# A change to a kernel

A Trainium2 kernel in raw Bass. Each change is traced through the code before it is run; then its result is given, and at the end why.

## The inputs

From the reference program:

~~~python
kernel_name = 'mk_seq_postln_d4_jaxref_r8_59cc02'
~~~

The reference program's inputs, by name, type and shape:

~~~text
L0_attn_x: float32 [4, 512, 512]
L0_attn_Win: float32 [64, 512]
L0_attn_bin: float32 [64]
L0_attn_ln1_w: float32 [4, 64]
L0_attn_ln1_b: float32 [4, 64]
L0_attn_phz_re: float32 [4, 64]
L0_attn_phz_im: float32 [4, 64]
L0_attn_lc_re: float32 [4, 64]
L0_attn_lc_im: float32 [4, 64]
L0_attn_sc_lin: float32 [4, 64]
L0_attn_ln2_w: float32 [4, 64]
L0_attn_ln2_b: float32 [4, 64]
L0_attn_W1: float32 [4, 256, 64]
L0_attn_b1: float32 [4, 256]
L0_attn_W2: float32 [4, 64, 256]
L0_attn_b2: float32 [4, 64]
L0_attn_lnl_w: float32 [64]
L0_attn_lnl_b: float32 [64]
L0_attn_Wout: float32 [512, 64]
L0_attn_bout: float32 [512]
L0_ffn_weight_scales: float32 [512, 32]
L0_ffn_weight_q: int32 [512, 512]
L1_attn_w_qkv: float32 [768, 512]
L1_attn_b_qkv: float32 [768]
L1_attn_w_dense: float32 [512, 512]
L1_attn_b_dense: float32 [512]
L1_ffn_w12: float32 [1024, 512]
L1_ffn_b12: float32 [1024]
L1_ffn_w3: float32 [512, 512]
L1_ffn_b3: float32 [512]
L2_attn_w_qkv: float32 [512, 768]
L2_attn_w_o: float32 [512, 512]
L2_ffn_W_base: float32 [512, 512]
L2_ffn_b_base: float32 [512]
L2_ffn_W_gate: float32 [8, 512]
L2_ffn_A: float32 [8, 16, 512]
L2_ffn_B: float32 [8, 512, 16]
L3_attn_Wq: float32 [512, 512]
L3_attn_Wk: float32 [512, 128]
L3_attn_Wv: float32 [512, 128]
L3_attn_Wo: float32 [512, 512]
L3_ffn_ln_w: float32 [512]
L3_ffn_gate_w: float32 [1792, 512]
L3_ffn_up_w: float32 [1792, 512]
L3_ffn_down_w: float32 [512, 1792]
~~~

## The kernel

This version passes the check below. Parts that the changes do not touch are left out, as marked.

~~~python
from collections import deque
from contextlib import ExitStack
import numpy as np
import concourse.bass as bass
from concourse import mybir
ALU = mybir.AluOpType
ACT = mybir.ActivationFunctionType
AX = mybir.AxisListType
F32 = mybir.dt.float32
BF16 = mybir.dt.bfloat16
I32 = mybir.dt.int32
U32 = mybir.dt.uint32
P = 128
NB = 4
S = 512
D = 512
TJ = S // P
DC = D // P
# ... lines 19 to 22 left out
GQ = NH // NKV
# ... lines 24 to 26 left out
QKV = QK + P
FF3 = 1792
MASKED = -1e30
NIT = 3 * NB
UNITS = 11
# ... lines 32 to 37 stand in the diff
SROWS = KROWS + 3
class Stage:
    def __init__(self, kind, per, base, order, follows):
        self.kind, self.per, self.base, self.order = kind, per, dict(base), order
        self.at_m = {key: n for n, key in enumerate(order)}
# ... lines 43 to 48 left out
M_FFN = [("xt", c) for c in range(DC)] + [("y", j) for j in range(TJ)]
M_BY_ACT = ("xt",)
NL = 4
# ... lines 52 to 59 left out
EXP_UNITS = ([(0, [h], 512) for h in range(4)] + [(1, [h], 384) for h in range(4)]
# ... lines 61 to 63 left out
CHUNKS = (CH - 1, 0, 1, 2, 3)
def attn_of(n):
    return n // NB + 1
def side_work(n):
# ... lines 68 to 74 left out
    before, after = n - 1, n + 1
# ... lines 76 to 80 left out
    if before >= 0:
        first = first[:-len(CHUNKS)] if after < NIT else []
        rest = [[(0.45, ("chunk", after, c))] for c in CHUNKS] if after < NIT else [[]] * len(CHUNKS)
# ... lines 84 to 98 left out
    return sorted(dealt, key=lambda d: d[0])
# ... lines 100 to 144 left out
def experts_work(n):
    items = [(0.45, ("xt", "f", n, c)) for c in range(DC)] + [(0, ("resid", "f", n))]
# ... lines 147 to 151 left out
        items += [(0.86, ("base", n, j, c)) for c in range(DC + 1)] + [(0, ("y", "f", n, j))]
    return items + [(0, ("ln", "f", n)), (0.5, ("gap",)), (0, ("lnx", "f", n))]
def normed(tag, n):
# ... lines 155 to 161 stand in the diff
def pieces(kind, k):
    if kind == "max":
        q, heads, w = max_unit(k[1] % UNITS)
        n = len(heads)
        last = [("DVE", "split", k[:1], 900)] if k[1] == 2 * UNITS - 1 else []
        return [("PE", "max", k, columns(n * (P + w), 0.43)), ("DVE", "negmax", k, 190 + columns(n * w, 1.05))] + last
    if kind == "shift":
        return [("PE", "shift", k, 300), ("DVE", "sh", k, 450)]
    if kind == "shio":
        return [("SP", "shift_out", k, 700), ("SP", "shift_in", k, 700)]
    if kind == "exp":
        key, heads, w = EXP_UNITS[k[1]]
# ... lines 174 to 176 left out
    if kind == "pv":
        return [("PE", "pv", k, 300 + columns(((512 + 384), (256 + 128))[k[1]], 1.68))]
    if kind == "ot":
        return [("ACT", "ot", k, ROWS_ACT)]
    if kind == "turn":
        return [("PE", "turn", k, TURN), ("DVE", "ctxt", k, 750)]
    if kind == "ct":
        return [("PE", "ct", k, TURN), ("ACT", "ct", k, ROWS_ACT)]
    if kind in ("dense", "gate", "up", "down"):
        return [("PE", kind, k, columns(512, 1.68))]
    if kind == "base":
        return [("PE", kind, k, columns(512, 1.68))]
    if kind == "proj":
        return [("PE", kind, k, columns((512, 256)[k[2]], 1.68))]
# ... lines 191 to 197 stand in the diff
                    ("ACT", "tab_tanh", (), 1600), ("DVE", "tab_c", (), 1850)]
        late = [("ACT", "lower", (), 1050)] if k[0] == 9 else []
        if k[0] > 6:
            return [("ACT", "tab_p", k, (1150, 1550, 1500)[k[0] - 7]), ("DVE", "tab_d", k, (1900, 2300, 900)[k[0] - 7])] + late
        return [("DVE", "tab_d", k, 1400 + columns(2 ** (k[0] - 1) * 4, 8))]
    if kind == "hln":
        return [("DVE", "hs", k, 1350), ("POOL", "hr", k, 1350), ("ACT", "hx", k, 1640)]
    if kind == "th":
        return [("PE", "th", k, TURN), ("ACT", "ut", k, 700)]
# ... lines 207 to 217 stand in the diff
        return [("PE", "qm", k, 880), ("ACT", "y16", k, ROWS_ACT)]
    if kind in ("sel", "begin", "half_bias"):
        return [("DVE", kind, (), {"sel": 1000, "begin": 3000, "half_bias": 250}[kind])]
    if kind == "decode":
        return [("ACT", "sign", k, 1150), ("POOL", "signed", k, 1260), ("DVE", "mag", k, 750), ("ACT", "steps", k, 1150),
                ("DVE", "decode", k, 2200)]
    if kind == "y":
        return [("DVE", "summed", k, 1500)]
    if kind == "ln":
        return [("DVE", "stats", k, 1250), ("POOL", "rstd", k, 2200 if k[0] in "lq" else 1050)]
    if kind == "lnx":
        return [("ACT", "nx", k, 2600) if k[0] in "lq" else ("DVE", "xn", k, 2800)]
# ... lines 230 to 259 left out
def order_of(engine, name, k):
    n = k[0] if k else None
    if name in ("inx", "qx") and engine == "ACT":
        before = [("inh_full" if name == "inx" else "qm_full", (n - 1,) + (() if name == "inx" else (TJ - 1,)))]
        return [(name + "_full", k)] + (before if n and k[1] == 0 else [])
    if name == "inx":
# ... lines 266 to 273 stand in the diff
        return [({"tab_pow": "tab_a", "tab_b": "tab_pow", "tab_tanh": "tab_b", "tab_c": "tab_tanh"}[name], ())]
    if name == "tab_d":
# ... lines 276 to 282 stand in the diff
        return [("hr", k)]
    if name == "th":
        return [("hx", k)]
    if name == "ut":
# ... lines 287 to 291 left out
    if name == "mod":
        return [("ut", k + (0,)), ("tab_d", (9,)), ("lower", ())]
    if name == "hm":
        return [("mod", k), ("sel", ())]
    if name == "sel":
        return [("x_in", (1,))]
    if name == "begin":
# ... lines 299 to 314 stand in the diff
        return [("nx", ("l", n))]
    if name == "qm":
# ... lines 317 to 323 stand in the diff
        return [("sign", k)]
    if name == "steps":
        return [("mag", k), ("tab_d", (9,))]
    if name == "decode":
        return [("steps", k), ("signed", k)]
    if name in HELD_BY and engine != "PE" and HELD_BY[name] == name:
        n = k[1] if name == "xt" else k[0]
    if name == "max":
        return [("keys", (n,)), ("queries", (2 * n + k[1] // UNITS,))]
    if name == "negmax":
# ... lines 334 to 381 left out
    if name in ("added", "filled"):
        before = (n, k[1] - 1) if k[1] else (n - 1, TJ - 1)
        late = [("turned", before)] if k[2] == 0 and before[0] >= 0 else []
        return [("proj_full", k)] + late + ([("pv_full", (8 * n - 9, 1))] if k[2] and k[1] == 0 and n >= 2 else [])
    if name == "turned":
        before = (n, k[1] - 1) if k[1] else (n - 1, TJ - 1)
# ... lines 388 to 464 left out
class Flow:
    def __init__(self):
        self.plan = []
        self.count, self.counts = {}, {}
        self.bank, self.bank_before = {}, {}
# ... lines 470 to 489 left out
        for engine in ("PE", "DVE", "ACT", "POOL"):
            for name, k in self.order[engine]:
                for sem_, key in signals(engine, name, k):
                    self.counts[sem_] = self.counts.get(sem_, 0) + 1
                    self.count[sem_, key] = self.counts[sem_]
    def try_out(self):
        todo = {e: {} for e in self.order}
        left = 0
        for at, (kind, *k) in enumerate(self.plan):
            for engine, name, key, ns in pieces(kind, tuple(k)):
                todo[engine].setdefault(name, deque()).append((at, key, ns))
                left += 1
        ended = {("load_proj", (1,)): 0, ("load_rope", (1,)): 0, ("codes_in", ()): 30000,
                 ("out_in", ()): 36000}
        for b in range(NB):
            ended["x_in", (b,)] = 8000 + 5000 * b
        free = dict.fromkeys(todo, 0)
        held = {}
        known = {}
        while left:
            best = None
            for engine, queues in todo.items():
                found = []
                low = min((q[0][0] for name, q in queues.items() if q and name not in AHEAD), default=0)
                for name, q in queues.items():
                    if not q or (engine == "PE" and name not in AHEAD and q[0][0] > low + LOOK):
                        continue
                    at, key, ns = q[0]
                    begin = known.get((engine, name, key))
                    if begin is None:
                        begin = 0
                        for end in self.needs(engine, name, key):
# ... lines 522 to 524 left out
                            begin = max(begin, ended[end])
                        if begin is None:
                            continue
# ... lines 528 to 534 stand in the diff
                    found.append((begin, at, name, key, ns, bank))
                if found:
                    first = min(f[0] for f in found)
                    pick = min((f for f in found if f[0] <= first), key=lambda f: f[1])
                    if best is None or pick[0] < best[1][0]:
                        best = engine, pick
            assert best, ("stuck", {e: {n: q[0] for n, q in qs.items() if q} for e, qs in todo.items()})
            engine, (begin, at, name, key, ns, bank) = best
            todo[engine][name].popleft()
            left -= 1
            self.order[engine].append((name, key))
            if bank is not None:
                unit = self.unit(name, key)
# ... lines 548 to 579 left out
    def needs(self, engine, name, k):
        out = order_of(engine, name, k)
        if out is None:
# ... lines 583 to 592 left out
            elif name == "hi":
                before = self.slot_before.get(k)
                out = [("chunk_full", k)] + ([("cw", before)] if before else [])
            elif name == "rest":
                before = self.slot_before.get(k)
# ... lines 598 to 603 left out
        assert out is not None, (engine, name, k)
        return out
    @staticmethod
    def unit(name, k):
        if name == "proj":
            return name, k[:3]
        if name in ("dense", "gate", "up", "down", "base"):
            return name, k[:2]
        return name, k
    @staticmethod
    def released(unit):
        kind, k = unit
        if kind == "proj":
            return "filled" if attn_of(k[0]) > 1 else "added", k
        if kind in ("dense", "down", "base", "last"):
            return "summed", ({"dense": "d", "last": "l"}.get(kind, "f"),) + k
        return HELD_BY[kind], k
    def xt_free(self, tag, n):
        use = self.xt_before[tag, n]
        if use is None:
            return "inh_full", (NB - 1,)
# ... lines 625 to 630 left out
        use = self.ct_before[kind, n]
        return "y_full", ("l", NB - 1, TJ - 1) if not use else ("d" if use[0] == "ct" else "f", use[1], TJ - 1)
    def emit_all(self):
        add = self.plan.append
# ... lines 635 to 702 left out
        kind = item[0]
# ... lines 704 to 731 left out
def program(nc, ins, out, kinds):
# ... lines 733 to 741 left out
    with ExitStack() as ctx:
        def sb(name, shape, dt):
            return ctx.enter_context(nc.sbuf_tensor(name, shape, dt))
        def flat_sem(name):
            return ctx.enter_context(nc.semaphore(name))
        ps = ctx.enter_context(nc.psum_tensor("ps", [P, 8, 512], F32))
# ... lines 748 to 751 left out
        weights = {k: flat_sem("w_" + k) for k in ("attn1", "in", "tables", "layers", "out", "fp4", "ffn1", "experts", "ffn3")}
# ... lines 753 to 758 left out
        made = {n: flat_sem("f_" + n) for n in sorted(flow.counts)}
        links = flat_sem("links")
# ... lines 761 to 769 left out
        xt = sb("xt", [P, DC, S], F32)
# ... lines 771 to 775 left out
        ident = sb("ident", [P, P], F32)
# ... lines 777 to 783 left out
        ct = big2[:, DC * (QKV + D):].rearrange("p (c n) -> p c n", c=DC)
        ht1 = ct
        wf = sb("wf", [P, 12 * D], F32)
# ... lines 787 to 797 left out
        rest = sb("rest", [P, 2, S], F32)
# ... lines 799 to 801 left out
        ctxt = sb("ctxt", [P, TJ, D], F32)
# ... lines 803 to 807 left out
        probs = big1[:, 7680:12800]
        qp = big1[:, 12800:14336].bitcast(BF16).rearrange("p (k s t) -> p k s t", k=2, s=3)
        negmax = sb("negmax", [P, 2, TJ, 8], F32)
        shr = sb("shr", [P, TJ, 8], F32)
        shp = sb("shp", [P, 2, TJ, 3, 8], BF16)
        sh = sb("sh", [P, 2, S], BF16)
# ... lines 814 to 839 left out
        flat_wd = big2[:, DC * QKV:DC * (QKV + D)]
        wq = flat_wd[:, 0:1024].bitcast(BF16).rearrange("p (c n) -> p c n", c=DC)
        xt16 = flat_wd[:, 1024:2048].bitcast(BF16).rearrange("p (c t) -> p c t", c=DC)
# ... lines 843 to 849 stand in the diff
        binb = wf[:, 3840:3904]
        lw = wf[:, 4096:4096 + NL * 391].rearrange("p (l n) -> p l n", l=NL)
        b2 = wf[:, 4096 + NL * 391:4096 + NL * 455].rearrange("p (l n) -> p l n", l=NL)
        flat_ct = big2[:, DC * (QKV + D):]
        hf = [big1[:, 8192 + 512 * q:8704 + 512 * q] for q in range(3)] + [flat_ct[:, 0:512]]
        u = [big1[:, 9728:10240]] + [flat_ct[:, 512 * q:512 * q + 512] for q in range(1, NB)]
        hn = [f.rearrange("p (j k d) -> p j k d", k=2, d=64) for f in hf]
        e2 = sb("e2", [P, 64], F32)
        steps_at = sb("steps_at", [P, 3], F32)
        sel2 = sb("sel2", [P, NL, 64], F32)
        hstat = sb("hstat", [P, NB, TJ, 6], F32)
# ... lines 861 to 870 left out
        def wait_made(engine, name, *key):
            engine.wait_ge(made[name], flow.count[name, key])
        def bank_of(kind, *k):
            return ps[:, flow.bank[kind, k], :]
# ... lines 875 to 878 left out
        def probs_of(i):
            key, heads, w = EXP_UNITS[i]
# ... lines 881 to 884 left out
        def _(sp):
            xin = ins["x"].rearrange("b (j p) d -> p (b j) d", p=P)
            def load(kind, *pairs):
                for dst, src in pairs:
                    sp.dma_start(dst, src).then_inc(weights[kind], 16)
# ... lines 890 to 898 left out
            def load_dense(A):
                if A > 1:
                    wait_made(sp, "y_full", "d", NB * (A - 1) - 1, TJ - 1)
                else:
                    wait_made(sp, "qm_full", NB - 1, TJ - 1)
# ... lines 904 to 909 left out
            def load_ffn1():
                wait_made(sp, "summed", "q", NB - 1, TJ - 1)
# ... lines 912 to 923 left out
            def parts_to_dram(n, c):
# ... lines 925 to 928 left out
                if c == CH - 1:
                    to = scr_k[n % 2]
                    for part, lo, hi in ((0, 0, 3), (1, 3, 5), (2, 5, 6)):
                        sp.dma_start(to[lo:hi].rearrange("s p t -> p s t"),
                                     qp[:, slot, part:part + 1, :].broadcast_to((P, hi - lo, S))).then_inc(parts_out[slot], 16)
# ... lines 934 to 956 left out
            def shift_to_dram(p):
                wait_made(sp, "sh", p)
                if p >= 2:
                    sp.wait_ge(shift_in[(p - 2) % 3], 16 * ((p - 2) // 3 + 1))
                sp.dma_start(scr_shift[p % 2], sh[0:24, p % 2, :]).then_inc(shift_out, 16)
# ... lines 962 to 996 left out
            sp.dma_start(ident[:], ins["ident"]).then_inc(start, 16)
# ... lines 998 to 1034 left out
        def _(pe):
# ... lines 1036 to 1043 left out
            def turn_x(st, b):
# ... lines 1045 to 1047 left out
                for c in range(DC):
                    m_wait(st, b, c)
                    for j in range(TJ):
                        mm = pe.transpose(mbank(c)[:, j * P:(j + 1) * P], xa[:, j, c * P:(c + 1) * P], ident[:])
                    mm.then_inc(sem["m_full"], 1)
            def gated(st, tiles, gate, up, ht, down):
                with pe.Fori(0, NB) as b:
                    turn_x(st, b)
                    pe.wait_ge(sem["m_act"], st.at("m_act", b, DC))
                    for m in range(tiles):
# ... lines 1058 to 1060 left out
                        for k, w in enumerate((gate, up)):
                            for c in range(DC):
                                mm = pe.matmul(ps[:, 2 * (m % 2) + k, :], w(c, m), xt[:, c, :],
                                               start=(c == 0), stop=(c == DC - 1))
                        mm.then_inc(sem["s_full"], 1)
                    pe.wait_ge(sem["s_dve"], st.at("s_dve", b, tiles))
                    for j in range(TJ):
                        m_wait(st, b, DC + j)
                        for m in range(tiles):
                            mm = pe.matmul(mbank(j), ht[:, m, j * P:(j + 1) * P], down(m),
                                           start=(m == 0), stop=(m == tiles - 1))
                        mm.then_inc(sem["m_full"], 1)
            def bank_for(kind, *k):
                before = flow.bank_before.get((kind, k))
                if before:
                    name, key = flow.released(before)
                    wait_made(pe, name, *key)
                return bank_of(kind, *k)
            def turn_tiles(bank, of):
                for j in range(TJ):
                    mm = pe.transpose(bank[:, j * P:(j + 1) * P], of(j), ident[:])
                return mm
            def turn_in(b, c):
                if c == 0:
                    pe.wait_ge(x_in[b], 16)
                bank = bank_for("inx", b, c)
                turn_tiles(bank, lambda j: x_rows(b, j)[:, c * P:(c + 1) * P]).then_inc(made["inx_full"], 1)
# ... lines 1088 to 1099 stand in the diff
                turn_tiles(bank, lambda j: hn[q][:, j].rearrange("p k d -> p (k d)")).then_inc(made["th_full"], 1)
# ... lines 1101 to 1110 stand in the diff
                pe.matmul(bank_for("f", l, q, k), lw[:, l, 7 + P * k:7 + P * (k + 1)], u[q], start=True, stop=True
# ... lines 1112 to 1124 stand in the diff
                wait_made(pe, "ut", NL, b, 0)
                pe.wait_ge(weights["out"], 48)
                pe.matmul(bank_for("last", b, j), u[b][:, j * P:(j + 1) * P], wout, start=True, stop=True
                          ).then_inc(made["y_full"], 1)
            def turn_rows16(b, c):
                wait_made(pe, "nx", "l", b)
                bank = bank_for("qx", b, c)
                turn_tiles(bank, lambda j: x_rows(b, j)[:, c * P:(c + 1) * P]).then_inc(made["qx_full"], 1)
            def four_bit_product(b, j):
                wait_made(pe, "qx", b, DC - 1)
                wait_made(pe, "decode", DC - 1)
                bank = bank_for("qm", b, j)
                for c in range(DC):
                    mm = pe.matmul(bank, xt16[:, c, j * P:(j + 1) * P], wq[:, c, :], start=(c == 0), stop=(c == DC - 1))
                mm.then_inc(made["qm_full"], 1)
            def max_scores(p, u):
# ... lines 1141 to 1152 left out
                for k, h in enumerate(heads):
                    mm = pe.matmul(bank[:, k, :], qt[0:KROWS, g % 6, h, q * P:(q + 1) * P], kt[0:KROWS, p % 3, g % 2, 0:w],
                                   start=False, stop=True, skip_group_check=True)
                mm.then_inc(made["max_full"], 1)
            def turn_shift(p):
                bank_for("shift", p)
                wait_made(pe, "split", p)
                for q in range(TJ):
                    mm = pe.transpose(bank16("shift", p)[0:24, q * P:(q + 1) * P],
                                      shp[:, p % 2, q].rearrange("p s h -> p (s h)"), identb)
                mm.then_inc(made["shift_full"], 1)
            def exp_scores(g, i):
                p = g // 2
                key, heads, w = EXP_UNITS[i]
# ... lines 1167 to 1172 left out
                for k, h in enumerate(heads):
                    mm = pe.matmul(bank[:, k, :], kt[0:SROWS, p % 3, g % 2, key * P:(key + 1) * P],
                                   qt[0:SROWS, g % 6, h, key * P:S], start=(k == 0), stop=True, skip_group_check=True)
                mm.then_inc(made["exp_full"], 1)
            def weigh(g, half_):
# ... lines 1178 to 1186 left out
                for key in (2 * half_, 2 * half_ + 1):
                    w = S - key * P
                    for h in range(GQ):
                        at = PROBS_AT[key] + h * w
                        mm = pe.matmul(ps[32 * h:32 * h + 32, 6 + g % 2, key * P:S], vs[:, n % 2, key, g % 8, :],
                                       probs[:, at:at + w], start=(key == 0), stop=(key == 3), skip_group_check=True)
                mm.then_inc(made["pv_full"], 1)
# ... lines 1194 to 1197 left out
            def turn_ct(n, c):
                wait_made(pe, "ctxt", 8 * n + 7)
                bank = bank_for("ct", n, c)
                turn_tiles(bank, lambda j: ctxt[:, j, c * P:(c + 1) * P]).then_inc(made["ct_full"], 1)
            def dense(n, j, c):
                if c == 0:
                    wait_made(pe, "ct", n, DC - 1)
                    pe.wait_ge(dense_in, 16 * attn_of(n))
                    bank_for("dense", n, j)
                mm = pe.matmul(bank_of("dense", n, j), ct[:, c, j * P:(j + 1) * P], wd[:, c, :],
                               start=(c == 0), stop=(c == DC - 1))
                if c == DC - 1:
                    mm.then_inc(made["y_full"], 1)
# ... lines 1211 to 1219 left out
            def project(n, j, half_, c):
                lo, hi = ((0, 512), (512, QKV))[half_]
                if c == 0:
                    wait_made(pe, "xt", "a", n, DC - 1)
                    pe.wait_ge(proj_in, 16 * attn_of(n))
                    bank_for("proj", n, j, half_)
                mm = pe.matmul(bank_of("proj", n, j, half_)[:, 0:hi - lo], xt[:, c, j * P:(j + 1) * P], wp[:, c, lo:hi],
                               start=(c == 0), stop=(c == DC - 1))
                if c == DC - 1:
                    mm.then_inc(made["proj_full"], 1)
# ... lines 1230 to 1233 left out
            def gate(n, m, c, at, kind, full):
                if c == 0:
                    wait_made(pe, "xt", "f", n, DC - 1)
                    pe.wait_ge(weights["ffn1"], 48)
                    bank_for(kind, n, m)
                mm = pe.matmul(bank_of(kind, n, m), wf1[:, c, at + m * P:at + (m + 1) * P], xt[:, c, :],
                               start=(c == 0), stop=(c == DC - 1))
                if c == DC - 1:
                    mm.then_inc(made[full], 1)
            def down(n, j, m):
# ... lines 1244 to 1246 left out
                mm = pe.matmul(bank_of("down", n, j), ht1[:, m, j * P:(j + 1) * P], wf1[:, m, 2 * D:3 * D],
                               start=(m == 0), stop=(m == DC - 1))
                if m == DC - 1:
                    mm.then_inc(made["y_full"], 1)
            def route(n, j):
                wait_made(pe, "xt", "f", n, DC - 1)
                pe.wait_ge(weights["experts"], 64)
                bank = bank_for("ag", n, j)
                for c in range(DC):
                    mm = pe.matmul(bank[:, 0:136], xt[:, c, j * P:(j + 1) * P], wb[:, c, D:648],
                                   start=(c == 0), stop=(c == DC - 1))
                mm.then_inc(made["ag_full"], 1)
            def turn_hw(n, j):
                wait_made(pe, "hw_in", n, j)
                bank = bank_for("hw", n, j)
                pe.transpose(bank[:, 0:P], hw[:, j, :], ident[:]).then_inc(made["hw_full"], 1)
            def experts_out(n, j, c):
# ... lines 1264 to 1269 left out
                pe.matmul(bank_of("base", n, j), hwt[:, j, :], wbt, start=False, stop=True).then_inc(made["y_full"], 1)
# ... lines 1271 to 1327 left out
            pe.wait_ge(weights["ffn3"], 32)
# ... lines 1329 to 1331 left out
        def _(act):
# ... lines 1333 to 1353 left out
            def gated_batch(st, b, tiles):
                xt_out(st, b, xt, lnw)
                for m in range(tiles):
                    act.wait_ge(sem["s_full"], st.at("s_full", b, m + 1))
                    act.wait_ge(sem["s_dve"], st.at("s_dve", b, max(0, m - 1)))
                    act.activation(g[m % 2], ps[:, 2 * (m % 2), :], ACT.Silu).then_inc(sem["s_act"], 1)
            def in_out(b, c):
                wait_made(act, "inx_full", b, c)
                if b and c == 0:
                    wait_made(act, "inh_full", b - 1)
                act.activation(xt[:, c, :], bank_of("inx", b, c), ACT.Copy).then_inc(made["inx"], 1)
            def decay():
                wait_made(act, "tab_b")
                act.activation(phz[:, 48:52], phz[:, 52:56], ACT.Tanh).then_inc(made["tab_tanh"], 1)
# ... lines 1368 to 1374 stand in the diff
                way = flow.norms.index((tag, n)) % 2
                wait_made(act, "rstd", tag, n)
                for j in range(TJ):
                    last = act.activation(x_rows(n, j), x_rows(n, j), ACT.Identity, bias=mv[:, way, 1, j:j + 1],
# ... lines 1379 to 1394 left out
            def signs(quarter):
                cols = slice(quarter * D, (quarter + 1) * D)
                if quarter == 0:
                    act.wait_ge(weights["fp4"], 80)
# ... lines 1399 to 1408 left out
            def turned_h(l, q, k):
                wait_made(act, "th_full", l, q, k)
                bank = bank_of("th", l, q, k)
                if l == NL:
                    act.wait_ge(weights["out"], 48)
                    act.activation(u[q], bank, ACT.Identity, bias=lnl[:, 1:2], scale=lnl[:, 0:1]
                                   ).then_inc(made["ut"], 1)
                    return
                act.wait_ge(weights["layers"], 96)
                if k == 0:
                    act.activation(u[q], bank, ACT.Silu, bias=lw[:, l, 1:2], scale=lw[:, l, 0:1]
                                   ).then_inc(made["ut"], 1)
                else:
                    act.activation(u[q], bank, ACT.Identity, bias=lw[:, l, 3:4], scale=lw[:, l, 2:3]
                                   ).then_inc(made["ut"], 1)
            def wide(l, q, k):
                wait_made(act, "f_full", l, q, k)
                act.activation(u[q] if k else hf[q], bank_of("f", l, q, k), ACT.Silu, bias=lw[:, l, 5 + k:6 + k]
                               ).then_inc(made["ft"], 1)
            def rows16(b, c):
                wait_made(act, "qx_full", b, c)
                if b and c == 0:
                    wait_made(act, "qm_full", b - 1, TJ - 1)
                act.activation(xt16[:, c, :], bank_of("qx", b, c), ACT.Copy).then_inc(made["qx"], 1)
            def round_product(b, j):
                wait_made(act, "qm_full", b, j)
# ... lines 1435 to 1441 stand in the diff
                key, heads, w = EXP_UNITS[i]
                if g:
                    wait_made(act, "pv_full", g - 1, key // 2)
                elif i == 0:
                    wait_made(act, "ut", NL, NB - 1, 0)
                wait_made(act, "exp_full", g, i)
                act.activation(probs_of(i), bank_of("exp", g, i)[:, 0:len(heads) * w], ACT.Exp,
                               scale=1.0 / 16 if attn_of(n) == 1 else 0.25).then_inc(made["probs"], 1)
            def out_heads(g):
# ... lines 1451 to 1453 left out
                act.activation(ots[:, g % 2], ps[:, 6 + g % 2, :], ACT.Copy).then_inc(made["ot"], 1)
            def ct_out(n, c):
# ... lines 1456 to 1459 left out
                act.activation(ct[:, c, :], bank_of("ct", n, c), ACT.Copy).then_inc(made["ct"], 1)
            def rows_out(tag, n, c):
# ... lines 1462 to 1465 left out
                act.activation(xt[:, c, :], bank_of("xt", tag, n, c), ACT.Copy).then_inc(made["xt"], 1)
            def fill(n, j, half_):
                wait_made(act, "proj_full", n, j, half_)
                bank = bank_of("proj", n, j, half_)
                if half_ == 0:
                    before = (n, j - 1) if j else (n - 1, TJ - 1)
                    if before[0] >= 0:
                        wait_made(act, "turned", *before)
# ... lines 1474 to 1480 left out
            def first_part(n, c):
# ... lines 1482 to 1485 left out
                act.activation(qp[:, slot, 0, :], bank_of("chunk", n, c), ACT.Copy).then_inc(made["hi"], 1)
            def second_part(n, c):
                wait_made(act, "rest", n, c)
                act.activation(qp[:, flow.slot[n, c], 1, :], rest[:, flow.slot[n, c], :], ACT.Copy).then_inc(made["mid"], 1)
# ... lines 1490 to 1504 left out
            def hw_out(n, j):
                wait_made(act, "hw_full", n, j)
                act.activation(hwt[:, j, :], bank_of("hw", n, j)[:, 0:P], ACT.Copy).then_inc(made["hw_out"], 1)
# ... lines 1508 to 1556 left out
            act.wait_ge(weights["ffn3"], 32)
            gated(ffn3, 14)
        @block.gpsimd
        def _(pool):
# ... lines 1561 to 1576 left out
            def flow_bias(tag, n):
                kind = "attn1" if tag == "d" else ("ffn1", "experts")[attn_of(n) - 1]
                pool.wait_ge(weights[kind], {"attn1": 32, "ffn1": 48, "experts": 64}[kind])
# ... lines 1580 to 1582 left out
            def last_bias(b, j):
                pool.wait_ge(weights["out"], 48)
                wait_made(pool, "inx_full", b, DC - 1)
                pool.tensor_tensor(x_rows(b, j), x_rows(b, j), bias_of["last"], ALU.add).then_inc(made["resl"], 1)
# ... lines 1587 to 1601 left out
            def cut(g, key):
                w = S - key * P
                wait_made(pool, "probs", g, KEY_ENDS[key])
# ... lines 1605 to 1638 left out
        def _(dve):
# ... lines 1640 to 1695 left out
            def tables_a():
                for k, value in enumerate((7.5, -8.0, -20.0)):
                    dve.memset(steps_at[:, k:k + 1], value)
                dve.wait_ge(weights["tables"], 32)
# ... lines 1700 to 1730 left out
            def tables_d(nth):
# ... lines 1732 to 1759 left out
                else:
                    wide = lambda w: w.unsqueeze(1).unsqueeze(3).broadcast_to((P, 2, NL, m))
                    dve.tensor_tensor(high, low, wide(r), ALU.mult)
                    step(dve.tensor_tensor(tmp[:, :, :, 0:m], low, wide(i), ALU.mult))
                    dve.tensor_tensor(high[:, 0], high[:, 0], tmp[:, 1, :, 0:m], ALU.subtract)
                    dve.tensor_tensor(high[:, 1], high[:, 1], tmp[:, 0, :, 0:m], ALU.add)
                    dve.wait_ge(scan_steps, squared)
# ... lines 1767 to 1790 stand in the diff
                then(last)
                dve.tensor_scalar(hsm[:, q, 0], hmv[:, q, :, 0], -1.0, None, ALU.mult)
                dve.tensor_scalar(hsm[:, q, 1], hmv[:, q, :, 1], EPS, None, ALU.add).then_inc(made["hs"], 1)
            def modulate(l, q):
                wait_made(dve, "ut", l, q, 0)
                wait_made(dve, "tab_d", 9)
                wait_made(dve, "lower")
                rho, init = phz[:, 48 + l:49 + l], phz[:, 56 + l:57 + l]
# ... lines 1799 to 1812 stand in the diff
                    norm(st, b, j, mbank(j))
                finish(st, b)
            def gated(st, n, ht):
# ... lines 1816 to 1837 left out
            def take_max(p, u):
                q, heads, w = max_unit(u % UNITS)
                h0 = GQ * (u // UNITS) + heads[0]
# ... lines 1841 to 1844 left out
                dve.tensor_reduce(negmax[:, p % 2, q, h0:h0 + n],
                                  bank_of("max", p, u)[:, 0:n * w].rearrange("p (h k) -> p h k", h=n),
                                  AX.X, ALU.max, negate=True).then_inc(made["negmax"], 1)
            def split_max(p):
                wait_made(dve, "negmax", p, 2 * UNITS - 1)
# ... lines 1850 to 1856 left out
            def take_shift(p):
# ... lines 1858 to 1860 left out
                dve.tensor_copy(sh[0:24, p % 2, :], bank16("shift", p)[0:24, 0:S]).then_inc(made["sh"], 1)
            def take_out(g):
# ... lines 1863 to 1866 left out
                if g:
                    wait_made(dve, "ctxt", g - 1)
# ... lines 1869 to 1871 left out
                dve.tensor_tensor(ctxt[:, :, at:at + GQ * HD].rearrange("p q (h d) -> p q h d", h=GQ),
                                  heads[:, :, :, 0:HD], rec[:].unsqueeze(3).broadcast_to((P, TJ, GQ, HD)), ALU.mult
                                  ).then_inc(made["ctxt"], 1)
            def take_product(tag, n, j):
                nth = flow.norms.index((tag, n))
                if tag == "q":
                    wait_made(dve, "y16", n, j)
# ... lines 1879 to 1889 left out
                dve.tensor_tensor(x_rows(n, j), added, x_rows(n, j), ALU.add).then_inc(made["summed"], 1)
                wait_made(dve, "summed", tag, n, j)
# ... lines 1892 to 1912 left out
            def fill(n, j, half_):
                wait_made(dve, "proj_full", n, j, half_)
                if n == 0 and j == 0:
                    dve.wait_ge(clearing, 2)
                    dve.wait_ge(weights["attn1"], 32)
# ... lines 1918 to 1927 left out
            def turn(n, j):
# ... lines 1929 to 1937 left out
                th = t2[:].rearrange("p (c w k) -> p c w k", w=2, k=64)
# ... lines 1939 to 1941 left out
                dve.tensor_tensor(th[:, :, 1, :], ah[:, :, 0, :], sin, ALU.mult).then_inc(made["turned"], 1)
            def combine(n, j):
# ... lines 1944 to 1948 left out
                th = t2[:].rearrange("p (c w k) -> p c w k", w=2, k=64)
# ... lines 1950 to 1952 left out
                dve.tensor_tensor(rh[:, :, 1, :], t1h[:, :, 1, :], th[:, :, 1, :], ALU.add).then_inc(made["rope"], 1)
            def first_rest(n, c):
                slot = flow.slot[n, c]
                wait_made(dve, "hi", n, c)
                before = flow.slot_before.get((n, c))
                if before:
                    wait_made(dve, "lo", *before)
                dve.tensor_tensor(rest[:, slot, :], bank_of("chunk", n, c), qp[:, slot, 0, :], ALU.subtract
                                  ).then_inc(made["rest"], 1)
# ... lines 1962 to 1971 left out
            def routed(n, j):
# ... lines 1973 to 1975 left out
                dve.tensor_copy(ag[:, j, :], bank_of("ag", n, j)[:, 0:136]).then_inc(made["agc"], 1)
# ... lines 1977 to 1980 left out
            def gating_logits(n):
                wait_made(dve, "agc", n, TJ - 1)
                dve.wait_ge(weights["experts"], 64)
# ... lines 1984 to 2018 left out
            def selections():
                dve.wait_ge(weights["layers"], 96)
# ... lines 2021 to 2033 left out
            def half_bias():
                dve.wait_ge(weights["ffn1"], 48)
                dve.tensor_scalar(bf1h[:], bf1[:, 0, :], 0.5, None, ALU.mult).then_inc(made["half_bias"], 1)
            def flow_vectors():
                for kind, k in flow.order["DVE"]:
# ... lines 2039 to 2045 left out
                        tables_d(*k)
                    elif kind == "mag":
# ... lines 2048 to 2063 stand in the diff
                        begin()
                    elif kind == "half_bias":
                        half_bias()
                    elif kind == "negmax":
# ... lines 2068 to 2070 left out
                    elif kind == "sh":
                        take_shift(*k)
                    elif kind == "ctxt":
                        take_out(*k)
                    elif kind == "summed":
# ... lines 2076 to 2182 left out
~~~

## The check

Each version is built for the chip and then run in the instruction-level simulator with its race detector on. The run must end, and the outputs must be finite and agree with the reference within bounds. A version can fail by a data race, a semaphore race, a deadlock, NaN or inf, wrong values, a read of memory that it has not written, or a refusal by the build. The simulator fills memory that was never written with NaN and refuses most reads of bytes that still belong to an earlier tile.

## Change 1, to the kernel above

~~~diff
--- before.py
+++ after.py
@@ -32,6 +32,7 @@
 LEAD = 12
 LAG = 3
 BANKS, MOST = (0, 1, 2, 3, 4, 5), (3, 3, 3, 6)
+NO_BANK = ("pv", "inh", "hm", "hd")
 FRONT = ("inx", "inh", "th", "hm", "f", "hd")
 AHEAD = FRONT + ("last", "qx", "qm")
 KROWS = 6 * HD
@@ -155,7 +156,7 @@
     return "nx" if tag in "lq" else "xn"
 LOOK = 40
 TURN, ROWS_ACT, ROWS_DVE = 450, 640, 730
-HELD_BY = {"inx": "inx", "inh": "h0", "th": "ut", "hm": "h1", "f": "ft", "hd": "h2", "qx": "qx", "qm": "y16", "max": "negmax", "exp": "probs", "shift": "sh", "turn": "ctxt", "ct": "ct", "xt": "xt", "chunk": "rest",
+HELD_BY = {"inx": "inx", "th": "ut", "f": "ft", "qx": "qx", "qm": "y16", "max": "negmax", "exp": "probs", "shift": "sh", "turn": "ctxt", "ct": "ct", "xt": "xt", "chunk": "rest",
            "ag": "agc", "hw": "hw_out", "gate": "zt", "up": "ht"}
 def columns(n, rate):
     return int(n * rate)
@@ -191,7 +192,7 @@
     if kind in ("inx", "qx"):
         return [("PE", kind, k, TURN), ("ACT", kind, k, ROWS_ACT)]
     if kind == "inh":
-        return [("PE", "inh", k, 3600), ("DVE", "h0", k, 450)]
+        return [("PE", "inh", k, 4100)]
     if kind == "tab":
         if k[0] == 0:
             return [("DVE", "tab_a", (), 2600), ("POOL", "tab_pow", (), 1050), ("DVE", "tab_b", (), 1200),
@@ -207,11 +208,11 @@
     if kind == "mod":
         return [("DVE", "mod", k, 3450)]
     if kind == "hm":
-        return [("PE", "hm", k, 900), ("DVE", "h1", k, 450)]
+        return [("PE", "hm", k, 900)]
     if kind == "f":
         return [("PE", "f", k, 870), ("ACT", "ft", k, 620)]
     if kind == "hd":
-        return [("PE", "hd", k, 2230), ("DVE", "h2", k, 450)]
+        return [("PE", "hd", k, 2230)]
     if kind == "last":
         return [("PE", "last", k, 870)]
     if kind == "qm":
@@ -266,8 +267,6 @@
         return [("x_in", (n,))]
     if name == "inh":
         return [("inx", (n, DC - 1))]
-    if name == "h0":
-        return [("inh_full", k)]
     if name == "tab_a":
         return []
     if name in ("tab_pow", "tab_b", "tab_tanh", "tab_c"):
@@ -276,7 +275,7 @@
         return [("tab_c", ())] if n == 1 else [("tab_p", k)] if n > 6 else [("tab_d", (n - 1,))]
     if name == "hs":
         q = k[1]
-        return [("h0", (q,)) if n == 0 and k[2] == 0 else ("h1", (n, q)) if k[2] else ("h2", (n - 1, q))]
+        return [("inh_full", (q,)) if n == 0 and k[2] == 0 else ("hm_full", (n, q)) if k[2] else ("hd_full", (n - 1, q))]
     if name == "hr":
         return [("hs", k)]
     if name == "hx":
@@ -299,16 +298,12 @@
         return [("decode", (DC - 1,))]
     if name == "half_bias":
         return [("load_ffn1", ())]
-    if name == "h1":
-        return [("hm_full", k)]
     if name == "f":
         return [("ut", (n, k[1], 1))]
     if name == "ft":
         return [("f_full", k)]
     if name == "hd":
-        return [("ft", k + (1,)), ("h1", k)]
-    if name == "h2":
-        return [("hd_full", k)]
+        return [("ft", k + (1,))]
     if name == "last":
         return [("ut", (NL, n, 0))] + ([("qm_full", (n - 1, TJ - 1))] if n else [])
     if name == "qx":
@@ -317,7 +312,7 @@
         return [("qx", (n, DC - 1)), ("decode", (DC - 1,))]
     if name == "y16":
         before = (n, k[1] - 2) if k[1] >= 2 else (n - 1, k[1] + 2)
-        return [("qm_full", k), ("summed", ("q",) + before) if before[0] >= 0 else ("h0", (NB - 1,))]
+        return [("qm_full", k), ("summed", ("q",) + before) if before[0] >= 0 else ("inh_full", (NB - 1,))]
     if name == "sign":
         return [("codes_in", ())]
     if name in ("mag", "signed"):
@@ -528,7 +523,7 @@
                         known[engine, name, key] = begin
                     begin = max(begin, free[engine])
                     bank = None
-                    if engine == "PE" and name != "pv" and self.unit(name, key) not in self.bank:
+                    if engine == "PE" and name not in NO_BANK and self.unit(name, key) not in self.bank:
                         bank, begin = self.room(held, ended, name, begin)
                         if bank is None:
                             continue
@@ -843,7 +838,7 @@
         tmp = big1[:, 6144:8192].rearrange("p (k l t) -> p k l t", k=2, l=NL)
         tab = big1[:, 12288:14336].rearrange("p (k l t) -> p k l t", k=2, l=NL)
         ta = wf[:, 0:2048].rearrange("p (l t) -> p l t", l=NL)
-        h = wf[:, 2048:3072].rearrange("p (q j d) -> p q j d", q=NB, d=64)
+        h = [ps[:, 6 + q // 2, 256 * (q % 2):256 * (q % 2) + 256].rearrange("p (j d) -> p j d", d=64) for q in range(NB)]
         wout = wf[:, 3072:3584]
         y16 = wf[:, 3584:4096].bitcast(BF16).rearrange("p (k n) -> p k n", k=2)
         win = wf[:, 3584:3840].rearrange("p (c n) -> p c n", c=DC)
@@ -1088,12 +1083,12 @@
             def project_in(b):
                 pe.wait_ge(weights["in"], 32)
                 wait_made(pe, "inx", b, DC - 1)
-                bank = bank_for("inh", b)
                 for j in range(TJ):
                     for c in range(DC):
-                        mm = pe.matmul(bank[:, j * 64:(j + 1) * 64], xt[:, c, j * P:(j + 1) * P], win[:, c, :],
-                                       start=(c == 0), stop=(c == DC - 1))
-                mm.then_inc(made["inh_full"], 1)
+                        pe.matmul(h[b][:, j], xt[:, c, j * P:(j + 1) * P], win[:, c, :], start=(c == 0), stop=False,
+                                  skip_group_check=True)
+                pe.matmul(h[b], ident[:], binb.unsqueeze(1).broadcast_to((P, TJ, 64)), start=False, stop=True,
+                          skip_group_check=True).then_inc(made["inh_full"], 1)
             def turn_h(l, q, k):
                 wait_made(pe, "hx", l, q, k)
                 bank = bank_for("th", l, q, k)
@@ -1101,10 +1096,9 @@
             def mix_out(l, q):
                 wait_made(pe, "mod", l, q)
                 wait_made(pe, "sel")
-                bank = bank_for("hm", l, q)
                 for j in range(TJ):
-                    mm = pe.matmul(bank[:, j * 64:(j + 1) * 64], u[q][:, j * P:(j + 1) * P], sel2[:, l, :],
-                                   start=True, stop=True)
+                    mm = pe.matmul(h[q][:, j], u[q][:, j * P:(j + 1) * P], sel2[:, l, :], start=False, stop=True,
+                                   skip_group_check=True)
                 mm.then_inc(made["hm_full"], 1)
             def widen(l, q, k):
                 wait_made(pe, "ut", l, q, 1)
@@ -1112,13 +1106,12 @@
                           ).then_inc(made["f_full"], 1)
             def narrow(l, q):
                 wait_made(pe, "ft", l, q, 1)
-                bank = bank_for("hd", l, q)
-                pe.matmul(bank[:, 0:256].rearrange("p (j d) -> p j d", d=64), ident[:],
-                          b2[:, l, :].unsqueeze(1).broadcast_to((P, TJ, 64)), start=True, stop=False, skip_group_check=True)
+                pe.matmul(h[q], ident[:], b2[:, l, :].unsqueeze(1).broadcast_to((P, TJ, 64)), start=False, stop=True,
+                          skip_group_check=True)
                 for j in range(TJ):
                     for k in range(2):
-                        mm = pe.matmul(bank[:, j * 64:(j + 1) * 64], (u[q] if k else hf[q])[:, j * P:(j + 1) * P],
-                                       lw[:, l, 263 + 64 * k:263 + 64 * (k + 1)], start=False, stop=(k == 1),
+                        mm = pe.matmul(h[q][:, j], (u[q] if k else hf[q])[:, j * P:(j + 1) * P],
+                                       lw[:, l, 263 + 64 * k:263 + 64 * (k + 1)], start=False, stop=True,
                                        skip_group_check=True)
                 mm.then_inc(made["hd_full"], 1)
             def project_out(b, j):
@@ -1368,7 +1361,7 @@
             def norm_h(l, q, k):
                 wait_made(act, "hr", l, q, k)
                 for j in range(TJ):
-                    last = act.activation(hn[q][:, j], h[:, q, j, :].unsqueeze(1).broadcast_to((P, 2, 64)), ACT.Identity,
+                    last = act.activation(hn[q][:, j], h[q][:, j].unsqueeze(1).broadcast_to((P, 2, 64)), ACT.Identity,
                                           bias=hsm[:, q, 3, j:j + 1], scale=hsm[:, q, 2, j:j + 1])
                 last.then_inc(made["hx"], 1)
             def flow_norm(tag, n):
@@ -1435,7 +1428,7 @@
                 if j >= 2 or b:
                     wait_made(act, "summed", "q", *((b, j - 2) if j >= 2 else (b - 1, j + 2)))
                 else:
-                    wait_made(act, "h0", NB - 1)
+                    wait_made(act, "inh_full", NB - 1)
                 act.activation(y16[:, j % 2, :], bank_of("qm", b, j), ACT.Copy).then_inc(made["y16"], 1)
             def weights_of(g, i):
                 n = g // 8
@@ -1767,24 +1760,15 @@
                 dve.tensor_tensor(r2, c[4], c[5], ALU.subtract)
                 dve.tensor_scalar(c[1], c[0], -2.0, None, ALU.mult)
                 dve.tensor_scalar(i2, c[0], 2.0, None, ALU.mult).then_inc(made["tab_d"], 1)
-            def wide_h(bank):
-                return bank[:, 0:256].rearrange("p (j d) -> p j d", j=TJ)
-            def take_in(b):
-                dve.wait_ge(weights["in"], 32)
-                wait_made(dve, "inh_full", b)
-                dve.tensor_tensor(h[:, b], wide_h(bank_of("inh", b)), binb.unsqueeze(1).broadcast_to((P, TJ, 64)), ALU.add
-                                  ).then_inc(made["h0"], 1)
             def h_stats(l, q, k):
                 if k:
-                    wait_made(dve, "h1", l, q)
+                    wait_made(dve, "hm_full", l, q)
                 elif l:
-                    wait_made(dve, "h2", l - 1, q)
+                    wait_made(dve, "hd_full", l - 1, q)
                 else:
-                    wait_made(dve, "h0", q)
-                if l or k:
-                    wait_made(dve, "hx", l - 1 + k, q, 1 - k)
+                    wait_made(dve, "inh_full", q)
                 for j in range(TJ):
-                    last = dve.bn_stats(hstat[:, q, j, :], h[:, q, j, :])
+                    last = dve.bn_stats(hstat[:, q, j, :], h[q][:, j])
                 then(last)
                 for j in range(TJ):
                     last = dve.bn_aggr(hmv[:, q, j, :], hstat[:, q, j, :])
@@ -1799,14 +1783,6 @@
                 then(dve.tensor_tensor(u[q], u[q], ta[:, l, :], ALU.mult))
                 then(dve.tensor_tensor_scan(u[q], rho.broadcast_to((P, S)), u[q], init, ALU.mult, ALU.add))
                 dve.tensor_tensor(u[q], u[q], ta[:, l, :], ALU.mult).then_inc(made["mod"], 1)
-            def add_mixed(l, q):
-                wait_made(dve, "hm_full", l, q)
-                wait_made(dve, "hx", l, q, 0)
-                dve.tensor_tensor(h[:, q], h[:, q], wide_h(bank_of("hm", l, q)), ALU.add).then_inc(made["h1"], 1)
-            def add_narrow(l, q):
-                wait_made(dve, "hd_full", l, q)
-                wait_made(dve, "hx", l, q, 1)
-                dve.tensor_tensor(h[:, q], h[:, q], wide_h(bank_of("hd", l, q)), ALU.add).then_inc(made["h2"], 1)
             def tiles(st, b):
                 for j in range(TJ):
                     dve.wait_ge(sem["m_full"], st.at("m_full", b, st.per["m_full"] - TJ + j + 1))
@@ -2048,16 +2024,10 @@
                         magnitudes(*k)
                     elif kind == "decode":
                         decode(*k)
-                    elif kind == "h0":
-                        take_in(*k)
                     elif kind == "hs":
                         h_stats(*k)
                     elif kind == "mod":
                         modulate(*k)
-                    elif kind == "h1":
-                        add_mixed(*k)
-                    elif kind == "h2":
-                        add_narrow(*k)
                     elif kind == "sel":
                         selections()
                     elif kind == "begin":
~~~

### Trace

1. The diff, hunk by hunk.
 - `NO_BANK` names pv, inh, hm and hd.
 - `HELD_BY` loses inh, hm and hd.
 - `pieces` loses the DVE parts h0, h1 and h2.
 - `order_of` moves `hs` and `y16` to `inh_full`, `hm_full` and `hd_full`; `hd` loses its h1 need.
 - `try_out` gives no rotating bank to `NO_BANK`.
 - `h` moves from `wf[:, 2048:3072]` to PSUM: `ps[:, 6 + q // 2, 256 * (q % 2):...]`.
 - `project_in`, `mix_out` and `narrow` accumulate into `h[q]`, and the bias `binb` goes through an identity matmul.
 - `norm_h` and `h_stats` read PSUM.
 - `round_product` waits on `inh_full`.
 - `take_in`, `add_mixed`, `add_narrow` and their dispatch branches go.

2. Layout. q=0 is bank 6, columns 0-255; q=1 is bank 6, columns 256-511; q=2 and q=3 are the same halves of bank 7. Each `h[q]` is [128, 4, 64] fp32, 1024 bytes per partition, so two fill a 2 KiB bank exactly. `h[b][:, j]` is 64 contiguous columns, within one bank. The slice is in bounds and needs no new SBUF.

3. Operand legality. The bias matmul has `ident[:]` as stationary and `binb.unsqueeze(1).broadcast_to((P, TJ, 64))` as moving operand, both in SBUF, 256 output columns. `bn_stats` has one PSUM input, and the ACTIVATE in `norm_h` reads PSUM and writes SBUF. The Trainium skill's PSUM page allows VectorE and ScalarE to read PSUM. Bias bytes are loaded behind `pe.wait_ge(weights["in"], 32)`, already at the head of `project_in`. This closes.

4. Are reads of the old `h` ordered without h1 and h2? `mix_out(l, q)` waits `mod`; `mod` waits `ut (l, q, 0)`; `turned_h` waits `th_full`; `turn_h` waits `hx (l, q, 0)`. So `norm_h` has read `h[q]` before the mix writes it. `narrow` waits `ft (l, q, 1)`, which goes back through `f_full`, `ut (l, q, 1)` and `th_full` to `hx (l, q, 1)`. The next `h_stats` waits the PE count that follows, so the removed `hx` waits protecting `hsm` are implied by the same chain. For one q the order holds.

5. Does the accumulation in `project_in` survive its flags? The line is `start=(c == 0), stop=False`, inside `for j` and `for c`. `start=True` is the first-matmul flag. By the Trainium skill's PSUM page, that flag clears the written-bits over the whole 2 KiB bank on every quadrant written, whatever columns the matmul itself addresses. Data stays. A matmul without it overwrites where a bit is clear and adds where it is set.

 Trip b=0, all 128 partitions, bank 6:
 - j=0, c=0: bits of bank 6 cleared, columns 0-63 written, bits set. c=1..3 add. Columns 0-63 hold the full product.
 - j=1, c=0: bits of bank 6 cleared, including columns 0-63. Columns 64-127 written and set; c=1..3 add.
 - j=2, c=0: cleared again; columns 128-191 end set.
 - j=3, c=0: cleared again; only columns 192-255 end set.
 - `pe.matmul(h[b], ident[:], binb..., start=False, ...)` covers columns 0-255. Columns 0-191 have clear bits, so the bias overwrites three finished products. Columns 192-255 have set bits, so the bias is added.
 
 After `inh_full` (0), row tiles 0, 1 and 2 of `h[0]` hold only `binb`; tile 3 holds product plus bias. The old code had the same per-j clears, but its DVE added the bias from the data, which the clears leave intact. The new last matmul depends on the bits.

6. Could the simulator clear only the addressed columns? `exp_scores` of the passing version uses `start=(k == 0)` with later heads k at `start=False` in other columns of the bank where a unit has several heads; `narrow` before the change opened with one start over all 256 columns. The printed `EXP_UNITS` entries have one head each and the rest is left out, so this is not proof. The check states that written-bits are followed, and the skill's rule is bank-wide, so step 5 stands.

7. The same flags across batches. `project_in(1)` starts in bank 6 four more times and clears all bits of q=0. If `mix_out(0, 0)` is issued after that, with columns 0-255 clear, its `start=False` matmuls replace the residual with the mixed term. If issued before, it adds. Which one occurs depends on PE order. For b=3 in bank 7 the first three tiles are lost as in step 5, on every order. Middle trip b=2: columns 0-191 of bank 7 likewise become bias only.

8. Do two engines meet in a bank? `h_stats(0, 0, 0)` waits only `inh_full` (0), and `norm_h(0, 0, 0)` only `hr`. Neither is ordered against `project_in(1)`, which writes the other half of bank 6. The skill says a TensorE write and a VectorE or ScalarE read of one bank and quadrant at once is a collision, even at disjoint columns. By the plan's own times, `inh` lasts 4100 while `hx` of batch 0 may run beside `inh` of batch 1. So the sharing is a chip hazard. The byte ranges are disjoint, so no byte is contested; whether the detector counts bank sharing is not printed.

9. Bank 6 and 7 handover. `weigh` writes `ps[32 * h:..., 6 + g % 2, ...]` with its own start at key 0. `weights_of` for g=0, i=0 waits `ut (NL, NB - 1, 0)`, which follows `hx (NL, 3, 0)`. For the other q, the in-order ACT queue and count-based semaphore put earlier-listed `hx` before; the ACT order itself is computed. No deadlock appears, since the removed semaphores' waits were either renamed to PE counts or dropped, and no printed wait on h0, h1 or h2 remains.

10. `y16` aliases `wf[:, 3584:4096]`, over `win` and `binb`. `wait_made(act, "inh_full", NB - 1)` waits for the bias matmul, the last reader of `binb`; the last reader of `win` is the matmul before it, and matmuls complete in program order. This closes.

11. Weighing. The overwritten products of step 5 happen in every batch on every schedule and leave finite numbers. Three of four row tiles enter the layers with the bias alone, so the normalised `h` and all later outputs are far from the reference. Step 7 adds a possible loss of residuals. The bank sharing of step 8 is the rival: if the detector treats it as a conflict, it would stop the run earlier, as a data race. The certain fault is ranked first, so the forecast is wrong values.

Verdict before the run: it gives wrong values (chance of passing: 4 in 100).

### Result

The version failed with a data race.

~~~text
PsumBankConflict: PSUM bank conflict (core 0): PE WRITE(ps) and the earlier DVE READ(ps) both use PSUM bank 6, partitions 0-31, and nothing orders them: the earlier instruction is DVE instruction #74 and engine PE is only synchronized with DVE instructions through #22.
Prior Instruction I-20817 : DVE BNStats out=[dt.float32@hstat_set+18:[[96, 128], [1, 6]]] in=[dt.float32@ps_set+3264:[[4096, 128], [1, 64]]]  update:S[links]++1
Current Instruction I-1291 :  PE Matmult wait:S[f_inx]>=8 out=[dt.float32@ps_set+3328:[[4096, 128], [1, 64]]] in=[dt.float32@wf_set+3584:[[6144, 128], [1, 64]], dt.float32@xt_set:[[2048, 128], [1, 128]]] start_tensor_calc=True stop_tensor_calc=False tile_size=(128, 128) tile_position=(0, 0) 
~~~

## Trying a fix

Step 8 found it. In the message the earlier DVE read at 3264 is bank 6 plus 192, `h[0]` tile 3, and the current PE write at 3328 is `h[1]` tile 0. The repair tried here orders the accesses of each pair's bank. Step 5's repeated start flag is mended too, since it would show next.

~~~diff
--- before.py
+++ after.py
@@ -489,4 +489,11 @@
                     self.count[sem_, key] = self.counts[sem_]
     def try_out(self):
+        self.apart, last = {}, {}
+        for kind, *k in self.plan:
+            if kind in ("inh", "hm", "hd", "hln"):
+                k = tuple(k)
+                pair = (k[0] if kind == "inh" else k[1]) // 2
+                self.apart["hs" if kind == "hln" else kind, k] = [last[pair]] if pair in last else []
+                last[pair] = ("hx" if kind == "hln" else kind + "_full", k)
         todo = {e: {} for e in self.order}
         left = 0
@@ -598,5 +605,5 @@
                 out = [("zt", k), ("up_full", k)] + ([self.ct_free("glu", k[0])] if k[1] == 0 else [])
         assert out is not None, (engine, name, k)
-        return out
+        return list(out) + self.apart.get((name, k), [])
     @staticmethod
     def unit(name, k):
@@ -866,4 +873,7 @@
         def wait_made(engine, name, *key):
             engine.wait_ge(made[name], flow.count[name, key])
+        def wait_apart(engine, name, *key):
+            for event, k in flow.apart[name, key]:
+                wait_made(engine, event, *k)
         def bank_of(kind, *k):
             return ps[:, flow.bank[kind, k], :]
@@ -1084,7 +1094,9 @@
                 pe.wait_ge(weights["in"], 32)
                 wait_made(pe, "inx", b, DC - 1)
+                wait_apart(pe, "inh", b)
                 for j in range(TJ):
                     for c in range(DC):
-                        pe.matmul(h[b][:, j], xt[:, c, j * P:(j + 1) * P], win[:, c, :], start=(c == 0), stop=False,
+                        pe.matmul(h[b][:, j], xt[:, c, j * P:(j + 1) * P], win[:, c, :],
+                                  start=(b % 2 == 0 and j == 0 and c == 0), stop=False,
                                   skip_group_check=True)
                 pe.matmul(h[b], ident[:], binb.unsqueeze(1).broadcast_to((P, TJ, 64)), start=False, stop=True,
@@ -1097,4 +1109,5 @@
                 wait_made(pe, "mod", l, q)
                 wait_made(pe, "sel")
+                wait_apart(pe, "hm", l, q)
                 for j in range(TJ):
                     mm = pe.matmul(h[q][:, j], u[q][:, j * P:(j + 1) * P], sel2[:, l, :], start=False, stop=True,
@@ -1107,4 +1120,5 @@
             def narrow(l, q):
                 wait_made(pe, "ft", l, q, 1)
+                wait_apart(pe, "hd", l, q)
                 pe.matmul(h[q], ident[:], b2[:, l, :].unsqueeze(1).broadcast_to((P, TJ, 64)), start=False, stop=True,
                           skip_group_check=True)
@@ -1768,4 +1782,5 @@
                 else:
                     wait_made(dve, "inh_full", q)
+                wait_apart(dve, "hs", l, q, k)
                 for j in range(TJ):
                     last = dve.bn_stats(hstat[:, q, j, :], h[q][:, j])
~~~

Each access of a shared bank now waits for the one before it in the plan, and `needs` holds the same edges, so the computed engine orders should agree with the emitted waits. One start per bank keeps the products and leaves the odd batch's bits clear for its first write. The risk is the left-out plan: if its order within a pair is not a legal one, scheduling is stuck. The handover to `weigh` also rests on the computed order. Chance of passing: 66 in 100.

The patched version passed the check.

The run confirms that the whole patch passes, though not on a chip. It cures the fault: chained waits order each pair's PE writes and DVE and ACT reads. That the plan gives a legal order was a guess at left-out lines; the pass bears it out. The patch gives up overlap between two batches' bank accesses. The start-flag hunk was not tested alone, and the handover to `weigh` still rests on the computed ACT order.

## Why change 1 failed

The Trainium skill's PSUM page gives the deciding rule: two engines' accesses to one bank and quadrant need an order, even at disjoint columns. Before the change, `bank_for("inh", b)` gave a rotating bank and waited for its last reader, and the statistics were read from `h` in SBUF. On a chip, the same page reports PSUM_COLLISION with wrong reads when such accesses overlap in time.

The trace in hindsight. Step 8 found the pair, then set it aside: "whether the detector counts bank sharing is not printed". That is true of the printed check, but the step itself cites the collision rule, and the check runs with the race detector on, so the unordered pair deserved first place. Step 11 ranked it as a mere rival, although the missing order does not depend on timing and a race stops the run before outputs are compared.

Step 5's fault stands by the PSUM page, but no run shows its wrong values alone. The patched version has one start per bank, in the even batch's first matmul. The odd batch never starts, so the cross-batch clearing of step 7 is gone too.

Step 6 says that the check states that written-bits are followed. The printed check does not say this, so step 5 rests on the PSUM page alone.

To carry over. When accumulators move to fixed PSUM banks and the bank waits are dropped, check that any two accesses by different engines to one bank and quadrant are ordered, in either direction and for two reads as well, even at disjoint columns. Also check that no start in a bank and quadrant clears written-bits on which a later matmul of another tile there still relies.
